# A change to a kernel

A Trainium2 kernel in raw Bass. Each change is traced through the code before it is run; then its result is given, and at the end why.

## The inputs

The reference program's inputs, by name, type and shape:

~~~text
L0_attn_x: float32 [4, 256, 256]
L0_attn_Wq: float32 [256, 256]
L0_attn_bq: float32 [256]
L0_attn_Wk: float32 [256, 256]
L0_attn_bk: float32 [256]
L0_attn_Wv: float32 [256, 256]
L0_attn_bv: float32 [256]
L0_attn_Wo: float32 [256, 256]
L0_attn_bo: float32 [256]
L0_ffn_router_weight: float32 [64, 256]
L0_ffn_gate_up_proj: float32 [64, 256, 192]
L0_ffn_down_proj: float32 [64, 96, 256]
L0_c: float32 [4, 256]
L0_wmod: float32 [256, 1536]
~~~

## The kernel

This version passes the check below. Parts that the changes do not touch are left out, as marked.

~~~python
import concourse.bass as bass
from concourse import mybir
from contextlib import ExitStack
def adaln_moe_program(nc, x, wqkvT, bias, woT, routerT, gate_up, down, cond, wmod,
                      rope, consts, token_ids, token_row, out):
    FP32, BF16, FP16 = mybir.dt.float32, mybir.dt.bfloat16, mybir.dt.float16
    I32, U32, FP32R = mybir.dt.int32, mybir.dt.uint32, mybir.dt.float32r
    ACT, ALU, AX = mybir.ActivationFunctionType, mybir.AluOpType, mybir.AxisListType
    B, S, H = x.shape
    P = 128
    TPB = S // P
    HC = H // P
    NH = 16
    D = H // NH
    E, _, GU = gate_up.shape
    I = GU // 2
    K = 8
    CAP = 128
    TOK = B * S
    SLOTS = E * CAP
    ROW = H + 4
    NACC = 3
    RING = 16
    SPREAD = tuple(range(8, 58, 7))
    OWN = SPREAD + tuple(range(E - 4, E))
    ADDED = tuple(e for e in range(E) if e not in OWN)
    NADD = len(ADDED)
    NPICK = len(OWN)
    NSPREAD = len(SPREAD)
    QUARTER = TOK // 4
    LOW_BITS = 12
    CUTS = 4
    ACCROWS = TOK + CAP
    EW = HC * (GU + 1) + H
    EARLY = 32
    GRP = 8
    SCALE = 1.0 / float(D) ** 0.5
    EPS = 1e-5
    FAR = -3.0e38
    BIGSLOT = 2 * SLOTS
    NEG = 2 * NH
    BEHIND = (6, 7)
    SCATTERED = K * (B * TPB - 1) - len(BEHIND)
    slot_rows = nc.dram_tensor("slot_rows", [SLOTS, ROW], FP32, kind="Internal").ap()
    sums = [nc.dram_tensor(f"sum{a}", [ACCROWS, H], FP32, kind="Internal").ap() for a in range(NACC)]
    mod_dram = nc.dram_tensor("mod_rows", [B, 2 * H], FP32, kind="Internal").ap()
    ctx = ExitStack()
    with ctx:
        def sb(name, shape, dt=FP32):
            return ctx.enter_context(nc.sbuf_tensor(name, shape, dt))
        def sem(name):
            return ctx.enter_context(nc.semaphore(name))
# ... lines 53 to 63 left out
        NXE = 8
# ... lines 65 to 91 left out
        SC = TPB * S - P
        scratch = region(arena, EARLY * EW, E * EW)
        last_probs = scratch([3, 512])
        v_aug = scratch([TPB, NH, 32])
        qT = scratch([NH // 2, S], FP16)
        last_att = scratch([512])
        att_tok = scratch([TPB, H])
# ... lines 99 to 111 left out
        rope1 = scratch([TPB, 2 * H])
        q_split = scratch([TPB, NH, 4, D], FP16)
        k_split = scratch([TPB, NH, 4, D], FP16)
        wqkv_sb = scratch([HC, 3 * H])
        AFTER_PV = 5
        AFTER_O = 8
        AFTER_RESIDUAL = 11
        AFTER_QK = 19
        ANYTIME = 28
        at = EARLY * EW + 3 * 512 + TPB * NH * 32
        before = region(arena, at, at + NH * S // 4)
        bias_p = before([3, P], BF16, parts=4 * H // P)
        at += NH * S // 4 + 512
        before = region(arena, at, at + TPB * H)
        bias_f = before([2, P], parts=4 * H // P)
        at += TPB * H + 2 * HC * S + HC * H + 3 * H
        before = region(arena, at, at + 2 * 4 * SC)
        wmod_sb = before([HC, 6 * H])
        early = region(stage, 0, stage.shape[1])
        rope_sb = sb("rope_sb", [P, TPB, 2, D])
        kz = sb("kz", [P, NH, S], FP16)
        kz_part = [kz[:, 2 * n:2 * n + 2, :].bitcast(FP32).rearrange("p a d -> p (a d)") for n in range(8)]
        ye_ring = [ye_more[:, n, :] for n in range(5)] + kz_part[4:8] + kz_part[0:4]
        ye_ring += [rows[:, t, 0:H] for t in range(TPB)] + [zero_row[:, 0:H]]
        sent = early([2, TPB, ROW])
        sent_idx = early([2, TPB, K], U32)
        rows2 = early([TPB, ROW])
        slot_idx2 = early([TPB, K], U32)
        ident16 = early([P], FP16)
        identb = early([P], BF16)
        maskb = early([P], BF16)
        maskTb = early([P], BF16)
        prefixb = early([P], BF16)
        onesb = sb("onesb", [P, P], BF16)[:, :]
        pickb = early([NH, P], BF16)
        ones3 = early([P], BF16, parts=3)
        bias3 = early([4 * H], BF16, parts=3)
        condT = sb("condT", [P, 4, HC, B])
        modT = sb("modT", [P, 4, B])
        modT2 = sb("modT2", [P, 4, B])
        stats = sb("stats", [P, B * TPB, 6])
        mv1 = sb("mv1", [P, B * TPB, 2])
        neg_mean = sb("neg_mean", [P, B * TPB])
        dump = h2T
        rs1 = sb("rs1", [P, 4, B * TPB])
        mv2 = sb("mv2", [P, TPB, 2])
        rs2 = sb("rs2", [P, 4, TPB])
        rmax = sb("rmax", [P, TPB, NH])
        negr = early([TPB, NH])
        neg2 = early([TPB, 2, NH], BF16)
        negT = early([TPB + 1, P], BF16)
        rden = sb("rden", [P, TPB, NH])
        logit = early([TPB, E])
        logit_rep = early([TPB, E])
        top8 = sb("top8", [P, TPB, K])
        exp8 = sb("exp8", [P, TPB, K])
        sum8 = sb("sum8", [P, TPB])
        sel = early([TPB, E], BF16)
        seen = early([TPB + 1, E], BF16)
        code = early([2, TPB, E])
        code8 = sb("code8", [P, TPB, K])
        slot_idx = sb("slot_idx", [P, TPB, K], U32)
        bank = [ctx.enter_context(nc.psum_tensor(f"bank{i}", [P, 512], FP32)) for i in range(8)]
        bank16 = [b[:, :].bitcast(FP16) for b in bank]
        bankb = [b[:, :].bitcast(BF16) for b in bank]
        s_c = sem("consts_loaded")
        s_rt = sem("rope_and_tokens_loaded")
        s_m = sem("wmod_loaded")
        s_x0 = sem("first_x_loaded")
        s_x = sem("x_loaded")
        s_w2 = sem("wo_and_router_loaded")
        s_w = sem("attn_weights_loaded")
        s_bias = sem("bias_loaded")
# ... lines 185 to 221 left out
        a_kT = sem("kT_ready")
        p_s1 = sem("scores_for_max")
        v_max = sem("max_taken")
        v_neg = sem("neg_max_split")
        p_negT = sem("neg_max_T")
        a_negT = sem("neg_max_T_ready")
# ... lines 228 to 233 left out
        p_attT = sem("attT_in_bank")
        a_attT = sem("attT_ready")
# ... lines 236 to 295 left out
        def picked(n, c0, c1):
            return own[n][:, c0:c1]
        def own_high(n):
            return own[n][:, TOK:TOK + H]
        def own_low(n):
            return own[n][:, TOK + H:TOK + 2 * H]
        def sum_of(i):
            return i % NACC
        def adds_before(i, a):
            return sum(1 for n in range(i) if sum_of(n) == a)
        fold_order = sorted(range(NACC), key=lambda a: max(i for i in range(NADD) if sum_of(i) == a))
        whole = fold_order[0]
        def late_bank(b, t):
            return bank[b + t][:, 0:H] if b == B - 1 else bank[b][:, t * H:(t + 1) * H]
        ALL = range(TPB)
        chunks = [(g, 0, 4, 0) for g in range(4)] + [(g, i0, 2, 1) for g in range(4) for i0 in (0, 2)]
        def back_bank(what, alt):
            return bank[{"attT": (6, 3), "o": (7, 1, 0), "h2T": (0, 2), "router": (7, 1)}[what][alt]]
        def probs_last(n):
            return last_probs[:, n % 3, :]
        def tiles(ts):
            return slice(ts[0], ts[-1] + 1)
        def own_rows(b):
            return isinstance(b, int) and b == B - 2
        def rows_of(b):
            return rows2 if own_rows(b) else rows
        def slots_of(b):
            return slot_idx2 if own_rows(b) else slot_idx
        def wait_rows_free(eng, b):
            eng.wait_ge(g_free, (1, 2, 1, 3)[b] if isinstance(b, int) else b + 1)
        def router_column(k, e0, e1):
            c = k * (GU + 1) + GU
            return expert_w[:, e0:e1, c:c + 1]
        def router_entries(k, e0, e1):
            return router_sb[:, k, e0:e1].rearrange("p (e o) -> p e o", o=1)
        r2 = rope2.rearrange("p (t h) -> p t h", t=TPB)
        def rope_part(t, n):
            return (rope1[:, t, n * H:(n + 1) * H].rearrange("p (h o d) -> p h o d", h=NH, o=1)
                    .broadcast_to([P, NH, 2, D]))
        block = ctx.enter_context(nc.Block())
        def linker(eng, chain):
            n = [0]
            def link(ins):
                n[0] += 1
                ins.then_inc(chain, 1)
                eng.wait_ge(chain, n[0])
            def clear():
                eng.sem_clear(chain)
                n[0] = 0
            return link, clear
# ... lines 346 to 365 left out
            def load_experts(e0, n, s):
                some = bass.ds(e0, n)
                for k in range(HC):
                    sp.dma_start(expert_w[:, some, k * (GU + 1):k * (GU + 1) + GU],
                                 gate_up[some, k * P:(k + 1) * P, :].rearrange("e p f -> p e f")).then_inc(s, 16)
                sp.dma_start(expert_w[0:I, some, HC * (GU + 1):EW],
                             down[some, :, :].rearrange("e i h -> i e h")).then_inc(s, 16)
            sp.wait_ge(s_zero, 1)
            def fill_slots(n):
                sp.dma_start(slot_rows[n * 1024:(n + 1) * 1024, :].rearrange("(e c) r -> c e r", c=CAP),
                             zero_row[:, None, :].broadcast_to([P, 8, ROW])).then_inc(s_fill, 16)
# ... lines 377 to 401 left out
            def load_slots(i, j, first):
                e = GRP * i + j
                if not first:
                    sp.wait_ge(v_meta, e - GRP + 1)
                    sp.wait_ge(p_xeT, e - GRP + 1)
                sp.dma_start(xe[:, j, :], slot_rows.rearrange("(e c) r -> c e r", c=CAP)[:, e, :]).then_inc(xe_ld[j], 16)
# ... lines 408 to 414 left out
            def load_eight(i):
                for j in range(GRP):
                    load_slots(i, j, False)
# ... lines 418 to 438 left out
        def _(pool):
# ... lines 440 to 451 left out
            def fresh_rows(b):
                r = rows_of(b)
                nc.gpsimd.memset(r[:, :, H + 3:H + 4], 0.0)
                return nc.gpsimd.tensor_copy(r[:, :, H + 2:H + 3].bitcast(I32),
                                             tok[:, TPB * b:TPB * (b + 1)].rearrange("p (t o) -> p t o", o=1))
# ... lines 457 to 480 left out
            def beside_last_attention(n):
                c = B - 1
                if n in (4, 5, 6, 7, 8, 9):
                    pool.wait_ge(p_s2, 12 * c + 1 + n)
                elif n == 10:
                    pool.wait_ge(p_pv, 4 * c + 8)
                elif n == 12:
                    pool.wait_ge(p_attT, B + 1)
                elif n == 14:
                    pool.wait_ge(p_o, B + 1)
            def beside(b, n):
# ... lines 492 to 515 left out
                elif n == 14 and b < B - 3:
                    pool.wait_ge(v_sel, it)
                elif n == 15 and b < B - 3:
                    pool.wait_ge(v_max, 12 * it + 10)
            def scatter(b):
# ... lines 521 to 529 left out
                for t in range(TPB):
                    pool.wait_ge(v_slot, TPB * b + t + 1)
                    for k in range(K):
                        if b < B - 2:
                            beside(b, K * t + k)
                        elif b == B - 2:
                            beside_last_attention(K * t + k)
                        pool.indirect_dma_start(
                            slot_rows, bass.IndirectOffsetOnAxis(ap=idx[:, t, k:k + 1], axis=0),
                            src[:, t, :], None, bounds_check=last_slot,
                            oob_is_err=False).then_inc(g_scat, 16)
                        if b < B - 2 and (t, k) == (0, 0):
                            fresh_rows((1, B - 1)[b]).then_inc(g_free, 1)
            def scatter_last(t, k, signal):
                pool.indirect_dma_start(
                    slot_rows, bass.IndirectOffsetOnAxis(ap=slots_of(B - 1)[:, t, k:k + 1], axis=0),
                    rows_of(B - 1)[:, t, :], None, bounds_check=last_slot, oob_is_err=False).then_inc(signal, 16)
# ... lines 547 to 551 left out
            for k in range(K):
                if k not in BEHIND:
                    scatter_last(0, k, g_scat)
            pool.wait_ge(a_rows, B + 1)
# ... lines 556 to 560 left out
            def add_expert(i, e):
                a = sum_of(i)
                pool.wait_ge(v_ye, e + 1)
                where = bass.IndirectOffsetOnAxis(ap=meta[:, 2, e:e + 1].bitcast(U32), axis=0)
                if adds_before(i, a):
                    pool.wait_ge(added[a], 16 * adds_before(i, a))
                    pool.indirect_dma_start(sums[a], where, ye_ring[i % RING], None,
                                            compute_op=ALU.add).then_inc(added[a], 16)
                else:
                    pool.indirect_dma_start(sums[a], where, ye_ring[i % RING], None).then_inc(added[a], 16)
# ... lines 571 to 573 left out
        def _(act):
# ... lines 575 to 578 left out
            def rstd_guess(rs):
                link(nc.scalar.activation(rs[:, 1, :], rs[:, 0, :], ACT.Ln))
                return nc.scalar.activation(rs[:, 2, :], rs[:, 1, :], ACT.Exp, scale=-0.5)
            act.wait_ge(v_var1, 1)
            rstd_guess(rs1[:, :, 0:TPB]).then_inc(a_rs1, 1)
            act.wait_ge(v_modT, 1)
            def front(it):
                act.wait_ge(p_xnT, it + 1)
                for k in range(HC):
                    nc.scalar.activation(h1T[:, k, :], bank[3][:, k * S:(k + 1) * S], ACT.Identity,
                                         bias=modT[:, k, bass.ts(it, 1)], scale=modT[:, 2 + k, bass.ts(it, 1)]).then_inc(a_h1T, 1)
            def high(it, t):
                act.wait_ge(v_rope, TPB * it + t + 1)
                nc.scalar.activation(q_split[:, t, :, 0:2, :], rope_part(t, 0), ACT.Copy).then_inc(a_hi, 1)
                nc.scalar.activation(k_split[:, t, :, 0::2, :], rope_part(t, 1), ACT.Copy).then_inc(a_hi, 1)
            def softmax(b, it):
                n = 0
                for g in range(4):
                    if g >= 2:
                        act.wait_ge(p_pv, 4 * b + g - 1)
                    for part in range(3):
                        act.wait_ge(p_s2, 12 * b + n + 1)
                        dst = probT[:, g % 2, part * 512:(part + 1) * 512]
                        nc.scalar.activation(dst, bank[4 + n % 3][:, :], ACT.Exp, scale=SCALE).then_inc(a_exp, 1)
                        n += 1
                    if it is not None and g in (1, 2):
                        high(it, g - 1)
                    if g >= 2:
                        half = g - 2
                        act.wait_ge(p_pv, 4 * b + 2 * half + 2)
                        nc.scalar.activation(att_sb[:, half, :], bank[7][:, :], ACT.Copy).then_inc(a_att, 1)
            def v_copy(it):
                act.wait_ge(p_v, TPB * (it + 1))
                nc.scalar.activation(v_aug[:, :, :, 0:D], bank[3][:, :].rearrange("p (t h d) -> p t h d", t=TPB, h=NH),
                                     ACT.Copy).then_inc(a_vaug, 1)
            def k_copy(it, t):
                act.wait_ge(p_qkT, 4 * it + 2 * t + 2)
                src = bank16[(0, 3)[t]].rearrange("p (g q) -> p g q", q=P)
                for half in range(2):
                    r = slice(64 * half, 64 * half + 64)
                    nc.scalar.activation(kz[r, half::2, t * P:(t + 1) * P], src[r, :, :], ACT.Copy).then_inc(a_kT, 1)
            def att_copy(ts, n, alt):
                act.wait_ge(p_attT, n)
                q = slice(ts[0] * P, (ts[-1] + 1) * P)
                nc.scalar.activation(attT[:, :, q], back_bank("attT", alt)[:, :].rearrange("p (k q) -> p k q", k=HC)[:, :, q],
                                     ACT.Copy).then_inc(a_attT, 1)
            def rstd(ts, n):
                act.wait_ge(v_x2, n)
                rstd_guess(rs2[:, :, tiles(ts)]).then_inc(a_rs2, 1)
            def h2_normalise(b, ts, n):
                act.wait_ge(v_nm, n)
                for t in ts:
                    nc.scalar.activation(r2[:, t, :], x_sb[:, TPB * b + t, :], ACT.Identity, bias=rs2[:, 1, t:t + 1],
                                         scale=rs2[:, 3, t:t + 1]).then_inc(a_xn2, 1)
            def h2_copy(b, ts, n, alt):
                act.wait_ge(p_h2T, n)
                q = slice(ts[0] * P, (ts[-1] + 1) * P)
                for k in range(HC):
                    src = back_bank("h2T", alt)[:, k * S:(k + 1) * S]
                    nc.scalar.activation(h2T[:, k, q], src[:, q], ACT.Identity, bias=modT2[:, k, bass.ds(b, 1)],
                                         scale=modT2[:, HC + k, bass.ds(b, 1)]).then_inc(a_h2T, 1)
            def rows_copy(b, ts, n, alt):
                act.wait_ge(p_rows, n)
                wait_rows_free(act, b)
                src = back_bank("h2T", alt)[:, :].rearrange("p (t h) -> p t h", t=TPB)
                nc.scalar.activation(rows_of(b)[:, tiles(ts), 0:H], src[:, tiles(ts), :], ACT.Copy).then_inc(a_rows, 1)
            def exp_sums(b, ts, n):
                act.wait_ge(v_top, n)
                for t in ts:
                    nc.scalar.activation(exp8[:, t, :], top8[:, t, :], ACT.Exp, bias=rows_of(b)[:, t, H:H + 1],
                                         accum_out=sum8[:, t:t + 1]).then_inc(a_sum, 1)
            def negs(it):
                act.wait_ge(p_negT, it + 1)
                neg = bankb[0][0:NEG, 0:S].rearrange("p (t q) -> p t q", t=TPB)
                nc.scalar.activation(negT[0:NEG, 0:TPB, :], neg, ACT.Copy).then_inc(a_negT, 1)
                nc.scalar.activation(negT[0:NEG, TPB, :], neg[:, 1, :], ACT.Copy).then_inc(a_negT, 1)
            def statistics(n0, n1):
                for n in range(n0, n1):
                    link(nc.scalar.activation(dump[:, n % TPB, :], x_sb[:, n, :], ACT.Identity, scale=1.0 / H,
                                              accum_out=mv1[:, n, 0:1]))
                link(nc.scalar.activation(neg_mean[:, n0:n1], mv1[:, n0:n1, 0], ACT.Copy, scale=-1.0 / float(H) ** 0.5))
                for n in range(n0, n1):
                    last = nc.scalar.activation(dump[:, n % TPB, :], x_sb[:, n, :], ACT.Square, scale=1.0 / float(H) ** 0.5,
                                                bias=neg_mean[:, n:n + 1], accum_out=mv1[:, n, 1:2])
                    if n < n1 - 1:
                        link(last)
                last.then_inc(a_stat, 1)
# ... lines 666 to 669 left out
            rstd_guess(rs1[:, :, TPB:2 * TPB]).then_inc(a_rs1, 1)
            high(0, 0)
            high(0, 1)
            act.wait_ge(g_csts, 1)
            v_copy(0)
# ... lines 675 to 683 left out
            def last_exp(n):
                if n >= 3:
                    act.wait_ge(p_pv, 4 * (B - 1) + (n - 2 if n < 8 else 5 + (n - 7) // 2))
                act.wait_ge(p_s2, 12 * (B - 1) + n + 1)
                nc.scalar.activation(probs_last(n), bank[1 + n % 2 if n < 4 else 4 + n % 3][:, :], ACT.Exp,
                                     scale=SCALE).then_inc(a_exp, 1)
            def last_att_copy(t):
                act.wait_ge(p_pv, 4 * (B - 1) + 4 * (t + 1))
                if t:
                    act.wait_ge(p_attq, TPB * (B - 1) + t)
                nc.scalar.activation(last_att, bank[(3, 2)[t]][:, :], ACT.Copy).then_inc(a_att, 1)
            def last_negs(t):
                act.wait_ge(p_negT, B + t)
                neg = bankb[(3, 0)[t]][0:NEG, t * P:(t + 1) * P]
                for slot in ((0,), (1, TPB))[t]:
                    nc.scalar.activation(negT[0:NEG, slot, :], neg, ACT.Copy).then_inc(a_negT, 1)
# ... lines 700 to 772 left out
            def high_of_own(n):
                act.wait_ge(v_cut, n + 1)
                nc.scalar.activation(own_high(n), own_cut[:, n % CUTS, :], ACT.Copy).then_inc(a_high, 1)
# ... lines 776 to 782 left out
        def _(pe):
            mm = nc.tensor.matmul
            def keep_warm(n, idle=bank[0]):
                for _ in range(n):
                    mm(idle[:, :], onesb, onesb[:, None, :].broadcast_to([P, 4, P]), start=True, stop=True)
# ... lines 788 to 797 left out
            def mod_columns(n0, n1):
                pe.wait_ge(s_m, 16)
                for n in range(n0, n1):
                    c = (n - 4 + HC) % (4 * HC)
                    for k in range(HC):
                        last = mm(bank[7][:, c * B:(c + 1) * B], wmod_sb[:, k, n * P:(n + 1) * P], condT[:, 3, k, :],
                                  start=k == 0, stop=k == HC - 1)
                last.then_inc(p_mod, 1)
            def mod_transpose():
                pe.wait_ge(v_mod, 1)
                nc.tensor.transpose(bank[7][0:B * 2 * HC, P:2 * P], gates.rearrange("p b n -> p (b n)"),
                                    ident).then_inc(p_modR, 1)
            def front(it):
                if not isinstance(it, int) or it > 0:
                    pe.wait_ge(a_kT, 2 * TPB * it)
                pe.wait_ge(v_xn, it + 1)
                for t in range(TPB):
                    for k in range(HC):
                        last = nc.tensor.transpose(bank[3][:, k * S + t * P:k * S + (t + 1) * P],
                                                   xn[:, t, k * P:(k + 1) * P], ident)
                last.then_inc(p_xnT, 1)
            def qkv(it, t, what=(0, 1)):
                pe.wait_ge(a_h1T, HC * (it + 1))
                for n in what:
                    dst, c0, c1 = ((bank[1 + t][:, :], 0, 2 * H), (bank[3][:, t * H:(t + 1) * H], 2 * H, 3 * H))[n]
                    for k in range(HC):
                        mm(dst, h1T[:, k, t * P:(t + 1) * P], wqkv_sb[:, k, c0:c1], start=k == 0, stop=False)
                    if isinstance(it, int) and it == 0 and t == 0:
                        pe.wait_ge(s_b3, 48)
                    mm(dst, ones3, bias3[:, c0:c1], start=False, stop=True).then_inc((p_qkv, p_v)[n], 1)
            def split_transposes(it, t):
                pe.wait_ge(v_split, TPB * it + t + 1)
                if t == 1:
                    pe.wait_ge(a_vaug, it + 1)
                for src, bk in ((q_split, (1, 2)[t]), (k_split, (0, 3)[t])):
                    flat = src[:, t, :, :, :].rearrange("p h a c -> p (h a c)")
                    for g in range(NH // 2):
                        last = nc.tensor.transpose(bank16[bk][:, g * P:(g + 1) * P], flat[:, g * P:(g + 1) * P], ident16)
                    last.then_inc(p_qkT, 1)
            def scores_for_max(it, n0, n1, b):
                for n in range(n0, n1):
                    g, i0, nh, qt = chunks[n]
                    if n in (0, 4):
                        pe.wait_ge(v_qT, TPB * it + qt + 1)
                        pe.wait_ge(a_kT, 2 * (TPB * it + qt + 1))
                    heads = groups[g][i0:i0 + nh]
                    bk = bank[4 + n % 3]
                    if n >= 3:
                        pe.wait_ge(v_max, 12 * it + n - 2)
                    w = (qt + 1) * P
                    view = bk[:, 0:len(heads) * w].rearrange("p (h k) -> p h k", k=w)
                    mm(view[:, :, w - P:w], identb, maskb[:, None, :].broadcast_to([P, len(heads), P]),
                       start=True, stop=False, skip_group_check=True)
                    for i, h in enumerate(heads):
                        last = mm(view[:, i, :], qT[:, h // 2, qt * P:(qt + 1) * P], kz[:, h, 0:w],
                                  start=False, stop=i == len(heads) - 1, skip_group_check=True)
                    last.then_inc(p_s1, 1)
            def neg_transposes(it):
                pe.wait_ge(v_neg, it + 1)
                if not isinstance(it, int) or it > 0:
                    pe.wait_ge(a_rows, it)
                for t in range(TPB):
                    last = nc.tensor.transpose(bankb[0][0:NEG, t * P:(t + 1) * P],
                                               neg2[:, t, :, :].rearrange("p c h -> p (c h)"), identb)
                last.then_inc(p_negT, 1)
            def corner(view, n):
                mm(view[:, :, 0:NEG], identb, maskTb[:, None, 0:NEG].broadcast_to([P, n, NEG]),
                   start=False, stop=False, skip_group_check=True)
# ... lines 866 to 904 left out
            def att_transposes(b):
                pe.wait_ge(a_att, 2 * b + 2)
                for t in range(TPB):
                    for g in range(4):
                        last = nc.tensor.transpose(bank[4 + t][:, g * P:(g + 1) * P],
                                                   att_sb[:, g // 2, (g % 2) * S + t * P:(g % 2) * S + (t + 1) * P], ident)
                    last.then_inc(p_attq, 1)
            def out_transposes(b, ts, alt):
                for t in ts:
                    pe.wait_ge(v_att, TPB * b + t + 1)
                    for k in range(HC):
                        last = nc.tensor.transpose(back_bank("attT", alt)[:, k * S + t * P:k * S + (t + 1) * P],
                                                   att_tok[:, t, k * P:(k + 1) * P], ident)
                last.then_inc(p_attT, 1)
            def o_proj(ts, n, alt, signal=p_o):
                pe.wait_ge(a_attT, n)
                for t in ts:
                    dst = back_bank("o", alt)[:, t * H:(t + 1) * H]
                    for k in range(HC):
                        mm(dst, attT[:, k, t * P:(t + 1) * P], wo_sb[:, k, :], start=k == 0, stop=False)
                    last = mm(dst, ones3, bias3[:, 3 * H:4 * H], start=False, stop=True)
                last.then_inc(signal, 1)
            def h2_transposes(b, ts, n, alt):
                for t in ts:
                    pe.wait_ge(a_xn2, TPB * b + t + 1)
                    for k in range(HC):
                        last = nc.tensor.transpose(back_bank("h2T", alt)[:, k * S + t * P:k * S + (t + 1) * P],
                                                   r2[:, t, k * P:(k + 1) * P], ident)
                last.then_inc(p_h2T, 1)
            def rows_transposes(ts, alt):
                for t in ts:
                    for k in range(HC):
                        last = nc.tensor.transpose(back_bank("h2T", alt)[:, t * H + k * P:t * H + (k + 1) * P],
                                                   h2T[:, k, t * P:(t + 1) * P], ident)
                last.then_inc(p_rows, 1)
            def router(ts, n, alt):
                pe.wait_ge(a_h2T, HC * n)
                for t in ts:
                    for k in range(HC):
                        last = mm(back_bank("router", alt)[:, t * E:(t + 1) * E], h2T[:, k, t * P:(t + 1) * P],
                                  router_sb[:, k, :], start=k == 0, stop=k == HC - 1)
                last.then_inc(p_log, 1)
            def ranks(ts, n, alt):
                pe.wait_ge(v_sel, n)
                for t in ts:
                    dst = back_bank("router", alt)[:, 256 + t * E:256 + (t + 1) * E]
                    mm(dst, prefixb, sel[:, t, :], start=True, stop=False)
                    last = mm(dst, onesb, seen[:, t, :], start=False, stop=True)
                last.then_inc(p_cum, 1)
            def one_round(it):
                b = it - 1
                attend(b)
                split_transposes(it, 0)
                att_transposes(b)
                split_transposes(it, 1)
                out_transposes(b, ALL, 0)
                scores_for_max(it, 0, 2, b)
                o_proj((0,), it, 2, p_o_front)
                o_proj((1,), it, 0)
                front(it + 1)
                scores_for_max(it, 2, 5, b)
                qkv(it + 1, 0, (0,))
                scores_for_max(it, 5, 6, b)
                qkv(it + 1, 0, (1,))
                scores_for_max(it, 6, 7, b)
                h2_transposes(b, ALL, it, 0)
                scores_for_max(it, 7, 9, b)
                router(ALL, it, 0)
                rows_transposes(ALL, 0)
                scores_for_max(it, 9, 11, b)
                qkv(it + 1, 1, (0,))
                ranks(ALL, it, 0)
                scores_for_max(it, 11, 12, b)
                qkv(it + 1, 1, (1,))
                neg_transposes(it)
            def last_scores(n):
                g, t, kt = (n, 0, 0) if n < 4 else ((n - 4) // 2, 1, n % 2)
                if 2 <= n < 4:
                    pe.wait_ge(a_exp, 12 * (B - 1) + n - 1)
                elif n >= 7:
                    pe.wait_ge(a_exp, 12 * (B - 1) + n - 2)
                view = bank[1 + n % 2 if n < 4 else 4 + n % 3][:, :].rearrange("p (h q) -> p h q", q=P)
                for i, h in enumerate(groups[g]):
                    mm(view[:, i, :], kz[:, h, kt * P:(kt + 1) * P], qT[:, h // 2, t * P:(t + 1) * P],
                       start=i == 0, stop=False, skip_group_check=True)
                    if t == kt and i == 0:
                        corner(view, 4)
                    last = mm(view[:, i, :], pickb[:, h, :], negT[:, t + kt, :],
                              start=False, stop=i == 3, skip_group_check=True)
                last.then_inc(p_s2, 1)
            def last_values(t, g):
                pe.wait_ge(a_exp, 12 * (B - 1) + (g + 1 if t == 0 else 2 * g + 6))
                for kt in range(t + 1):
                    slot = probs_last(g if t == 0 else 4 + 2 * g + kt)
                    for i, h in enumerate(groups[g]):
                        last = mm(bank[(3, 2)[t]][32 * i:32 * i + 32, g * P:(g + 1) * P], v_aug[:, kt, h, :],
                                  slot[:, i * P:(i + 1) * P], start=kt == 0, stop=kt == t, skip_group_check=True)
                last.then_inc(p_pv, 1)
            def last_att_transposes(t):
                pe.wait_ge(a_att, 2 * (B - 1) + t + 1)
                for g in range(4):
                    last = nc.tensor.transpose(bank[(1, 5)[t]][:, g * P:(g + 1) * P],
                                               last_att[:, g * P:(g + 1) * P], ident)
                last.then_inc(p_attq, 1)
            def last_neg_transposes(t):
                pe.wait_ge(v_neg, B + t)
                if t == 1:
                    pe.wait_ge(a_rows, B - 1)
                nc.tensor.transpose(bankb[(3, 0)[t]][0:NEG, t * P:(t + 1) * P],
                                    neg2[:, t, :, :].rearrange("p c h -> p (c h)"), identb).then_inc(p_negT, 1)
            def last_round():
                it, b = B - 1, B - 2
# ... lines 1017 to 1020 left out
                out_transposes(b, ALL, 0)
                scores_for_max(it, 0, 2, b)
                o_proj((0,), it, 0, p_o_front)
                o_proj((1,), it, 1)
                scores_for_max(it, 2, 5, b)
                keep_warm(6)
                scores_for_max(it, 5, 7, b)
                h2_transposes(b, ALL, it, 0)
                scores_for_max(it, 7, 8, b)
                last_neg_transposes(0)
                router(ALL, it, 0)
                scores_for_max(it, 8, 9, b)
                pe.wait_ge(a_negT, TPB * (B - 1) + 1)
                last_scores(0)
                last_scores(1)
                rows_transposes(ALL, 0)
                scores_for_max(it, 9, 10, b)
                ranks(ALL, it, 0)
                last_scores(2)
                last_values(0, 0)
                last_scores(3)
                last_values(0, 1)
                scores_for_max(it, 10, 11, b)
                last_values(0, 2)
                scores_for_max(it, 11, 12, b)
                last_values(0, 3)
                last_neg_transposes(1)
# ... lines 1048 to 1192 left out
        def _(dve):
            link, clear = linker(dve, vch)
            V = nc.vector
            V.memset(onesb, 1.0).then_inc(v_ones, 1)
            dve.wait_ge(a_tanh, 1)
            link(V.scalar_tensor_tensor(condT[:, 2, :, :], condT[:, 1, :, :], 1.0, condT[:, 0, :, :], ALU.add, ALU.mult))
            V.tensor_scalar(condT[:, 3, :, :], condT[:, 2, :, :], 0.5, None, ALU.mult).then_inc(v_silu, 1)
            def statistics(n0, n1):
                for n in range(n0, n1):
                    link(V.bn_stats(stats[:, n, :], x_sb[:, n, :]))
                for n in range(n0, n1):
                    link(V.bn_aggr(mv1[:, n, :], stats[:, n, :]))
                V.tensor_scalar(rs1[:, 0, n0:n1], mv1[:, n0:n1, 1], EPS, None, ALU.add).then_inc(v_var1, 1)
            def refine(rs):
                link(V.scalar_tensor_tensor(rs[:, 1, :], rs[:, 2, :], -0.5, rs[:, 2, :], ALU.mult, ALU.mult))
                link(V.tensor_tensor(rs[:, 1, :], rs[:, 1, :], rs[:, 0, :], ALU.mult))
                link(V.scalar_tensor_tensor(rs[:, 3, :], rs[:, 1, :], 1.5, rs[:, 2, :], ALU.add, ALU.mult))
            dve.wait_ge(s_x0, 16)
            statistics(0, TPB)
            dve.wait_ge(a_rs1, 1)
            refine(rs1[:, :, 0:TPB])
            def modulation_front():
                dve.wait_ge(p_modT, 1)
                modv = bank[4][:, 0:4 * B].rearrange("p (n b) -> p n b", b=B)
                link(V.tensor_copy(modT[:, 0:2, :], modv[:, 0:2, :]))
                V.tensor_scalar(modT[:, 2:4, :], modv[:, 2:4, :], 1.0, None, ALU.add).then_inc(v_modT, 1)
            def modulation_columns():
                dve.wait_ge(p_mod, 2)
                cols = bank[7][:, 0:B * 4 * HC].rearrange("p (n b) -> p n b", b=B)
                link(V.tensor_copy(modT2[:, 0:HC, :], cols[:, 2 * HC:3 * HC, :]))
                link(V.tensor_scalar(modT2[:, HC:2 * HC, :], cols[:, 3 * HC:4 * HC, :], 1.0, None, ALU.add))
                g = gates
                link(V.tensor_copy(g, bank[7][:, 0:B * 2 * HC].rearrange("p (n b) -> p b n", b=B)))
                link(V.tensor_scalar(mod_t[:, 0, :, :], g, 0.0, 2.0, ALU.is_ge, ALU.mult))
                link(V.tensor_scalar(mod_t[:, 0, :, :], mod_t[:, 0, :, :], 1.0, None, ALU.subtract))
                link(V.scalar_tensor_tensor(mod_t[:, 1, :, :], g, -1.0, g, ALU.mult, ALU.max))
                V.scalar_tensor_tensor(g, mod_t[:, 1, :, :], 0.25, mod_t[:, 0, :, :], ALU.max,
                                       ALU.mult).then_inc(v_mod, 1)
            def normalise(it):
                for t in range(TPB):
                    n = TPB * it + t
                    ins = V.tensor_scalar(xn[:, t, :], x_sb[:, n, :], mv1[:, n, 0:1], rs1[:, 3, bass.ts(n, 1)],
                                          ALU.subtract, ALU.mult)
                    if t == TPB - 1:
                        ins.then_inc(v_xn, 1)
                    else:
                        link(ins)
            def rope_tile(it, t):
                dve.wait_ge(p_qkv, TPB * it + t + 1)
                qk = bank[1 + t][:, :]
                pairs = qk.rearrange("p (m i two) -> p m i two", i=D // 2, two=2)
                r2 = rope2.rearrange("p (m i two) -> p m i two", i=D // 2, two=2)
                heads = 2 * NH
                cos = rope_sb[:, t, 0, None, :].broadcast_to([P, heads, D])
                sin = rope_sb[:, t, 1, :].rearrange("p (i two) -> p i two", two=2)
                link(V.tensor_tensor(rope1[:, t, :].rearrange("p (m d) -> p m d", d=D),
                                     qk.rearrange("p (m d) -> p m d", d=D), cos, ALU.mult))
                for o in range(2):
                    link(V.tensor_tensor(r2[:, :, :, o], pairs[:, :, :, 1 - o],
                                         sin[:, None, :, o].broadcast_to([P, heads, D // 2]), ALU.mult))
                V.tensor_tensor(rope1[:, t, :], rope1[:, t, :], rope2, ALU.add).then_inc(v_rope, 1)
                dve.wait_ge(v_rope, TPB * it + t + 1)
            def low(it, t):
                dve.wait_ge(a_hi, 2 * (TPB * it + t + 1))
                link(V.tensor_tensor(q_split[:, t, :, 2:4, :], rope_part(t, 0), q_split[:, t, :, 0:2, :], ALU.subtract))
                V.tensor_tensor(k_split[:, t, :, 1::2, :], rope_part(t, 1), k_split[:, t, :, 0::2, :],
                                ALU.subtract).then_inc(v_split, 1)
            def q_copy(it, t):
                dve.wait_ge(p_qkT, 4 * it + 2 * t + 1)
                src = bank16[(1, 2)[t]].rearrange("p (g q) -> p g q", q=P)
                V.tensor_copy(qT[:, :, t * P:(t + 1) * P], src).then_inc(v_qT, 1)
            def maxima(it, n0, n1):
                for n in range(n0, n1):
                    g, i0, nh, qt = chunks[n]
                    par, half = g // 2, g % 2
                    dve.wait_ge(p_s1, 12 * it + n + 1)
                    w = (qt + 1) * P
                    src = bank[4 + n % 3][:, 0:nh * w].rearrange("p (h k) -> p h k", k=w)
                    h0 = par + 8 * half + 2 * i0
                    V.tensor_reduce(rmax[:, qt, h0:h0 + 2 * nh - 1:2], src, AX.X, ALU.max).then_inc(v_max, 1)
            def split_maxima(it, ts=range(TPB)):
                dve.wait_ge(v_max, 12 * it + (12 if ts[-1] else 4))
                a = slice(ts[0], ts[-1] + 1)
                link(V.tensor_scalar(negr[:, a, :], rmax[:, a, :], -1.0, None, ALU.mult))
                link(V.tensor_copy(neg2[:, a, 0, :], negr[:, a, :]))
                V.tensor_tensor(neg2[:, a, 1, :], negr[:, a, :], neg2[:, a, 0, :], ALU.subtract).then_inc(v_neg, 1)
            def attention_out(b, ts, banks):
                for t in ts:
                    dve.wait_ge(p_attq, TPB * b + t + 1)
                    src = bank[banks[t]][:, :].rearrange("p (m c) -> p m c", c=32)
                    link(V.reciprocal(rden[:, t, :], src[:, :, D]))
                    dst = att_tok[:, t, :].rearrange("p (m par d) -> p par m d", par=2, d=D)
                    V.tensor_tensor(dst, src[:, :, 0:D].rearrange("p (par m) d -> p par m d", par=2),
                                    rden[:, t, :].rearrange("p (par m o) -> p par m o", par=2, o=1).broadcast_to([P, 2, NH // 2, D]),
                                    ALU.mult).then_inc(v_att, 1)
            def residual(b, ts, n, alt):
                dve.wait_ge(p_o, n)
                dve.wait_ge(s_mb, 48)
                for_all = tiles(ts)
                xb = x_sb[:, bass.ds(TPB * b + ts[0], len(ts)), :]
                link(V.tensor_tensor(r2[:, for_all, :], back_bank("o", alt)[:, :].rearrange("p (t h) -> p t h", t=TPB)[:, for_all, :],
                                     mrow(b, ts), ALU.mult))
                link(V.tensor_tensor(xb, xb, r2[:, for_all, :], ALU.add))
                for t in ts:
                    link(V.bn_stats(stats[:, t, :], x_sb[:, TPB * b + t, :]))
                for t in ts:
                    link(V.bn_aggr(mv2[:, t, :], stats[:, t, :]))
                V.tensor_scalar(rs2[:, 0, for_all], mv2[:, for_all, 1], EPS, None, ALU.add).then_inc(v_x2, 1)
            def residual_by_tile(b, n, banks):
                dve.wait_ge(s_mb, 48)
                for t, done in ((0, p_o_front), (1, p_o)):
                    dve.wait_ge(done, n)
                    xt = x_sb[:, bass.ds(TPB * b + t, 1), :]
                    rt = r2[:, t:t + 1, :]
                    ot = back_bank("o", banks[t])[:, t * H:(t + 1) * H].rearrange("p (t h) -> p t h", t=1)
                    link(V.tensor_tensor(rt, ot, gaB[:, bass.ds(b, 1), :], ALU.mult))
                    link(V.tensor_tensor(xt, xt, rt, ALU.add))
                    link(V.bn_stats(stats[:, t, :], x_sb[:, TPB * b + t, :]))
                for t in ALL:
                    link(V.bn_aggr(mv2[:, t, :], stats[:, t, :]))
                V.tensor_scalar(rs2[:, 0, :], mv2[:, :, 1], EPS, None, ALU.add).then_inc(v_x2, 1)
            def finish_rstd(ts, n):
                a = tiles(ts)
                dve.wait_ge(a_rs2, n)
                refine(rs2[:, :, a])
                V.scalar_tensor_tensor(rs2[:, 1, a], mv2[:, a, 0], -1.0, rs2[:, 3, a], ALU.mult, ALU.mult).then_inc(v_nm, 1)
            def picks(b, ts, n, alt):
                a = tiles(ts)
                wait_rows_free(dve, b)
                dve.wait_ge(p_log, n)
                lg = back_bank("router", alt)[:, 0:TPB * E].rearrange("p (t e) -> p t e", t=TPB)
                if not isinstance(n, int):
                    link(V.tensor_copy(logit[:, a, :], lg[:, a, :]))
                    lg = logit
                for t in ts:
                    link(V.max(top8[:, t, :], lg[:, t, :]))
                for t in ts:
                    link(V.match_replace(logit_rep[:, t, :], top8[:, t, :], lg[:, t, :], FAR))
                last = V.tensor_tensor(sel[:, a, :], lg[:, a, :], logit_rep[:, a, :], ALU.not_equal)
                if len(ts) == TPB:
                    link(last)
                    last = V.tensor_tensor(seen[:, 1, :], seen[:, 0, :], sel[:, 0, :], ALU.add)
                last.then_inc(v_sel, 1)
                V.tensor_scalar(rows_of(b)[:, a, H:H + 1], top8[:, a, 0:1], -1.0, None, ALU.mult).then_inc(v_top, 1)
                dve.wait_ge(v_sel, n)
                if ts == (0,):
                    link(V.tensor_tensor(seen[:, 1, :], seen[:, 0, :], sel[:, 0, :], ALU.add))
                base = cst[:, None, 4 * P + NH:4 * P + NH + E].broadcast_to([P, len(ts), E])
                link(V.tensor_tensor(code[:, 1, a, :], sel[:, a, :], base, ALU.mult))
            def slots(b, ts, n, alt):
                a = tiles(ts)
                dve.wait_ge(p_cum, n)
                rank = back_bank("router", alt)[:, 256:256 + TPB * E].rearrange("p (t e) -> p t e", t=TPB)[:, a, :]
                link(V.scalar_tensor_tensor(code[:, 0, a, :], rank, -1.0, code[:, 1, a, :], ALU.mult, ALU.add))
                V.scalar_tensor_tensor(code[:, 0, a, :], rank, float(CAP), code[:, 0, a, :], ALU.is_le, ALU.mult).then_inc(v_rank, 1)
                dve.wait_ge(v_rank, n + 1)
                if len(ts) == TPB:
                    link(V.tensor_tensor(seen[:, 0, :], seen[:, TPB - 1, :], sel[:, TPB - 1, :], ALU.add))
                for t in ts:
                    link(V.max(code8[:, t, :], code[:, 0, t, :]))
                dve.wait_ge(a_sum, TPB * b + ts[-1] + 1)
                link(V.reciprocal(rows_of(b)[:, a, H + 1], sum8[:, a]))
                for t in ts:
                    V.tensor_scalar(slots_of(b)[:, t, :], code8[:, t, :], -1.0, float(BIGSLOT), ALU.mult, ALU.add).then_inc(v_slot, 1)
            def n_chain():
                return chain_count[0]
            chain_count = [0]
            plain_link, plain_clear = link, clear
            def link(ins):
                chain_count[0] += 1
                plain_link(ins)
            def clear():
                chain_count[0] = 0
                plain_clear()
            def mrow(b, ts):
                ga = last_ga if isinstance(b, int) and b == B - 1 else gaB[:, bass.ts(b, 1), :]
                return ga.broadcast_to([P, len(ts), H])
            normalise(0)
            modulation_front()
            V.memset(seen[:, :, :], 0.0).then_inc(v_rank, 1)
# ... lines 1373 to 1375 left out
            dve.wait_ge(s_c, 16)
            dve.wait_ge(s_rt, 32)
            rope_tile(0, 0)
            rope_tile(0, 1)
            low(0, 0)
            low(0, 1)
            q_copy(0, 0)
            dve.wait_ge(a_rs1, 2)
            refine(rs1[:, :, TPB:2 * TPB])
            normalise(1)
            q_copy(0, 1)
            maxima(0, 0, 4)
            modulation_columns()
            dve.wait_ge(a_stat, 2)
            V.tensor_scalar(rs1[:, 0, 2 * TPB:], mv1[:, 2 * TPB:, 1], EPS, None, ALU.add).then_inc(v_var1, 1)
            maxima(0, 4, 12)
            split_maxima(0)
            dve.wait_ge(a_rs1, 3)
            refine(rs1[:, :, 2 * TPB:])
            def one_round(it):
                b = it - 1
                rope_tile(it, 0)
                rope_tile(it, 1)
                low(it, 0)
                low(it, 1)
                normalise(it + 1)
                q_copy(it, 0)
                attention_out(b, ALL, (4, 5))
                q_copy(it, 1)
                maxima(it, 0, 2)
                residual_by_tile(b, it, (2, 0))
                maxima(it, 2, 3)
                finish_rstd(ALL, it)
                maxima(it, 3, 9)
                picks(b, ALL, it, 0)
                maxima(it, 9, 12)
                split_maxima(it)
                slots(b, ALL, it, 0)
            def last_joined_round():
                it, b = B - 1, B - 2
                rope_tile(it, 0)
                rope_tile(it, 1)
                low(it, 0)
                low(it, 1)
                q_copy(it, 0)
                attention_out(b, ALL, (4, 5))
                q_copy(it, 1)
                maxima(it, 0, 2)
                residual_by_tile(b, it, (0, 1))
                maxima(it, 2, 3)
                finish_rstd(ALL, it)
                maxima(it, 3, 4)
                split_maxima(it, (0,))
                maxima(it, 4, 7)
                picks(b, ALL, it, 0)
                slots(b, ALL, it, 0)
                maxima(it, 7, 12)
                split_maxima(it, (1,))
            with dve.Fori(1, B - 1) as it:
                clear()
# ... lines 1436 to 1451 left out
            def expert_steps(s):
                j, first, last_ = s % GRP, s < GRP, s >= E
                if not last_:
                    dve.wait_ge(xe_ld[j], 16 * (s // GRP) + 16)
                    V.tensor_copy(meta[:, 0:3, s:s + 1],
                                  xe[:, j, H:H + 3].rearrange("p (c o) -> p c o", o=1)).then_inc(v_meta, 1)
                if not (first and j < 1) and not (last_ and j > 0):
                    q = (j - 1) % GRP
                    gu = bank[2 + q % 2]
                    dve.wait_ge(a_w, s)
                    if not (first and j < 3):
                        dve.wait_ge(p_hidT, s - 2)
                    link(V.scalar_tensor_tensor(hid0[:, q % 2, :], tanhg[:, q % 2, :], 1.0, gu[:, 0:I], ALU.add, ALU.mult))
                    V.scalar_tensor_tensor(hid[:, q % 2, :], hid0[:, q % 2, :], 0.5, gu[:, I:GU],
                                           ALU.mult, ALU.mult).then_inc(v_hid, 1)
                if not (first and j < 3):
                    e, q = s - 3, (j - 3) % GRP
                    dve.wait_ge(p_ye, e + 1)
# ... lines 1470 to 1478 left out
                    V.tensor_scalar(dst, bank[6 + q % 2][:, 0:H], gatew[:, q:q + 1], meta[:, 1, e:e + 1],
                                    ALU.mult, ALU.mult).then_inc(v_ye, 1)
            def token_of_slot(n):
                e = OWN[n]
                dve.wait_ge(v_meta, e + 1)
                link(V.tensor_copy(token_f[:, n:n + 1], meta[:, 2, e:e + 1].bitcast(I32)))
            def pick_tokens(n, c0, c1):
                if n == 0:
                    dve.wait_ge(s_tr, 64)
                V.tensor_scalar(picked(n, c0, c1), token_sb[:, c0:c1], token_f[:, n:n + 1], None,
                                ALU.is_equal).then_inc(v_pick, (c1 - c0) // QUARTER)
            def cut_of_own(n):
                dve.wait_ge(v_ye, OWN[n] + 1)
                if n >= CUTS:
                    dve.wait_ge(a_high, n - CUTS + 1)
                V.tensor_tensor(own_cut[:, n % CUTS, :].bitcast(I32), own_ye[:, n % CUTS, :].bitcast(I32),
                                mask.broadcast_to([P, H]), ALU.bitwise_and).then_inc(v_cut, 1)
            def low_of_own(n):
                dve.wait_ge(v_cut, n + 1)
                V.tensor_tensor(own_low(n), own_ye[:, n % CUTS, :], own_cut[:, n % CUTS, :],
                                ALU.subtract).then_inc(v_low, 1)
            link(V.memset(mask, -(1 << LOW_BITS)))
            for s in range(E + 3):
# ... lines 1502 to 1519 left out
            def add_sum(b, a):
                dve.wait_ge(sum_ld[a][b], 16)
                return V.tensor_tensor(part[:, whole, b, :, :], part[:, whole, b, :, :], part[:, a, b, :, :], ALU.add)
            def add_late(b):
                dve.wait_ge(p_late, b + 1)
                return V.tensor_tensor(part[:, whole, b, :, :], part[:, whole, b, :, :],
                                       bank[b][:, :].rearrange("p (t h) -> p t h", t=TPB), ALU.add)
            def out_rows(b):
                return x_sb[:, TPB * b:TPB * b + TPB, :]
            def gated(b):
                s0 = part[:, whole, b, :, :]
                link(V.tensor_tensor(s0, s0, gbB[:, b:b + 1, :].broadcast_to([P, TPB, H]), ALU.mult))
                return V.tensor_tensor(out_rows(b), out_rows(b), s0, ALU.add)
            def gated_late(b):
                dve.wait_ge(p_late, b + 1)
                for t in range(TPB):
                    link(V.tensor_tensor(late_t[:, t, :], late_bank(b, t), gbB[:, b, :], ALU.mult))
                return V.tensor_tensor(out_rows(b), out_rows(b), late_t[:, :, :], ALU.add)
# ... lines 1538 to 1552 left out
def kernel(**inputs):
# ... lines 1554 to 1558 left out
    B, S, H = a["attn_x"].shape
    D, P, E, CAP = 16, 128, a["ffn_router_weight"].shape[0], 128
# ... lines 1561 to 1594 left out
    args = [nc.dram_tensor(f"in_{n}", v.shape, mybir.dt.from_np(v.dtype), kind="ExternalInput").ap()
            for n, v in arrays.items()]
    args.append(nc.dram_tensor("out_y", (B, S, H), mybir.dt.float32, kind="ExternalOutput").ap())
# ... lines 1598 to 1601 left out
~~~

## The check

Each version is built for the chip and then run in the instruction-level simulator with its race detector on. The run must end, and the outputs must be finite and agree with the reference within bounds. A version can fail by a data race, a semaphore race, a deadlock, NaN or inf, wrong values, a read of memory that it has not written, or a refusal by the build. The simulator fills memory that was never written with NaN and refuses most reads of bytes that still belong to an earlier tile. The race detector takes semaphore waits and drains, with what follows from them, as order. Queue order serves between TensorE's matmuls and transposes, except in the row-tile case below; on another engine it does not order a compute instruction's write after an earlier compute instruction's read, whatever the distance. It also counts as data races, when nothing orders them, two engines on one PSUM bank and 32-partition quadrant, reads included; two matmuls from different row tiles of one tiling mode into one bank and quadrant; and two Pool instructions in which different Q7 cores both read or both write the same 16 partitions, the cores being counted from each operand's start partition. A wait on an engine's compute instruction covers its earlier compute instructions. Most reads of SBUF or PSUM bytes last written under another tensor's name are refused, padding included.

## Change 1, to the kernel above

~~~diff
--- before.py
+++ after.py
@@ -157,7 +157,6 @@
         mv2 = sb("mv2", [P, TPB, 2])
         rs2 = sb("rs2", [P, 4, TPB])
         rmax = sb("rmax", [P, TPB, NH])
-        negr = early([TPB, NH])
         neg2 = early([TPB, 2, NH], BF16)
         negT = early([TPB + 1, P], BF16)
         rden = sb("rden", [P, TPB, NH])
@@ -601,8 +600,10 @@
                         dst = probT[:, g % 2, part * 512:(part + 1) * 512]
                         nc.scalar.activation(dst, bank[4 + n % 3][:, :], ACT.Exp, scale=SCALE).then_inc(a_exp, 1)
                         n += 1
-                    if it is not None and g in (1, 2):
-                        high(it, g - 1)
+                    if g == 1:
+                        high(it, 0)
+                    elif g == 3:
+                        high(it, 1)
                     if g >= 2:
                         half = g - 2
                         act.wait_ge(p_pv, 4 * b + 2 * half + 2)
@@ -958,20 +959,20 @@
                 att_transposes(b)
                 split_transposes(it, 1)
                 out_transposes(b, ALL, 0)
-                scores_for_max(it, 0, 2, b)
+                scores_for_max(it, 0, 3, b)
                 o_proj((0,), it, 2, p_o_front)
                 o_proj((1,), it, 0)
                 front(it + 1)
-                scores_for_max(it, 2, 5, b)
+                scores_for_max(it, 3, 5, b)
                 qkv(it + 1, 0, (0,))
                 scores_for_max(it, 5, 6, b)
                 qkv(it + 1, 0, (1,))
                 scores_for_max(it, 6, 7, b)
                 h2_transposes(b, ALL, it, 0)
-                scores_for_max(it, 7, 9, b)
+                scores_for_max(it, 7, 10, b)
                 router(ALL, it, 0)
                 rows_transposes(ALL, 0)
-                scores_for_max(it, 9, 11, b)
+                scores_for_max(it, 10, 11, b)
                 qkv(it + 1, 1, (0,))
                 ranks(ALL, it, 0)
                 scores_for_max(it, 11, 12, b)
@@ -1273,9 +1274,9 @@
             def split_maxima(it, ts=range(TPB)):
                 dve.wait_ge(v_max, 12 * it + (12 if ts[-1] else 4))
                 a = slice(ts[0], ts[-1] + 1)
-                link(V.tensor_scalar(negr[:, a, :], rmax[:, a, :], -1.0, None, ALU.mult))
-                link(V.tensor_copy(neg2[:, a, 0, :], negr[:, a, :]))
-                V.tensor_tensor(neg2[:, a, 1, :], negr[:, a, :], neg2[:, a, 0, :], ALU.subtract).then_inc(v_neg, 1)
+                link(V.tensor_scalar(neg2[:, a, 0, :], rmax[:, a, :], -1.0, None, ALU.mult))
+                V.scalar_tensor_tensor(neg2[:, a, 1, :], rmax[:, a, :], -1.0, neg2[:, a, 0, :],
+                                       ALU.mult, ALU.subtract).then_inc(v_neg, 1)
             def attention_out(b, ts, banks):
                 for t in ts:
                     dve.wait_ge(p_attq, TPB * b + t + 1)
@@ -1397,18 +1398,18 @@
                 rope_tile(it, 0)
                 rope_tile(it, 1)
                 low(it, 0)
+                normalise(it + 1)
                 low(it, 1)
-                normalise(it + 1)
                 q_copy(it, 0)
                 attention_out(b, ALL, (4, 5))
                 q_copy(it, 1)
-                maxima(it, 0, 2)
+                maxima(it, 0, 3)
                 residual_by_tile(b, it, (2, 0))
-                maxima(it, 2, 3)
+                maxima(it, 3, 4)
                 finish_rstd(ALL, it)
-                maxima(it, 3, 9)
+                maxima(it, 4, 10)
                 picks(b, ALL, it, 0)
-                maxima(it, 9, 12)
+                maxima(it, 10, 12)
                 split_maxima(it)
                 slots(b, ALL, it, 0)
             def last_joined_round():
~~~

### Trace

1. The diff, in order:
 - `negr` (`early([TPB, NH])`, 32 fp32, 128 bytes) is removed; later `early` buffers move down.
 - ACT `softmax`: `high(it, 0)` stays at g=1, `high(it, 1)` moves from g=2 to g=3, and the `it is not None` test goes. Touches q_split, k_split, v_rope, a_hi.
 - PE `one_round`: score chunk 2 moves ahead of both `o_proj` calls and `front`; chunk 9 moves ahead of `router` and `rows_transposes`. Touches banks 4 to 6, p_s1.
 - DVE `split_maxima`: two instructions instead of three, on rmax and neg2.
 - DVE `one_round`: `normalise(it + 1)` moves between the two `low` calls; `maxima` ranges become 0-3, 3-4, 4-10, 10-12.

2. Removal of `negr`. The printed uses are all inside `split_maxima`, and all are replaced. The shift is 128 bytes, so 4-byte starts stay aligned. `region` is partly left out, but space only shrinks.

3. `split_maxima`. Does the bf16 pair keep its value? The first instruction writes `neg2[:, a, 0, :]` as bf16 of -rmax, just as the copy of `negr` did. The second computes rmax * -1 minus the high part, in fp32 internally. Negation is exact, so the low part is unchanged. Both inputs are SBUF on 128 partitions, legal for VectorE. The `link` waits for the first instruction before the second reads its output, which matters because the Trainium skill (VectorE) says the DRAIN does not make a same-engine read-after-write safe. The wait on v_max 12*it+12 (or +4 for tile 0) covers rmax.

4. neg2 is now written by the first instruction. Could PE still read the previous round's neg2? `neg_transposes` of the previous round signals p_negT, ACT `negs` copies it, and the corresponding scores and exps lead to `att_transposes` and p_attq, which `attention_out` waits on in this round, ahead of `split_maxima`. `attend` is left out, yet its printed counterpart `last_scores` consumes negT. No new opening is visible.

5. `high(it, 1)` at g=3. It waits on v_rope 2*it+2. For it=1 that is 4, given by DVE `rope_tile(1, 1)`, which needs only p_qkv 4 from the preceding round. DVE then waits in `low(it, 0)` for a_hi 2*(2*it+1)=6, met at g=1, and in `low(it, 1)` for 8, met at g=3. PE `split_transposes(it, 0)` needs only v_split 3, and `split_transposes(it, 1)` comes after `att_transposes`. ACT in g=3 needs p_pv 4*b+2 and the scores, neither of which depends on DVE's low part. No cycle appears. Calls with it=None would lie in left-out lines; they cannot be judged.

6. `normalise(it + 1)` earlier. It writes xn. Has PE finished `front(it)`? `rope_tile(it, 0)` waited on p_qkv, whose matmuls waited on a_h1T, which followed p_xnT. The read is over. v_xn comes at it+2 as before, and `front(it + 1)` waits for it. This closes.

7. Chunk 9 moved on PE. It goes to bank 4+9%3=4 and waits v_max 12*it+7, the maximum of chunk 6, which DVE takes in `maxima(it, 4, 10)` before `picks`. DVE's chunk 9 waits p_s1 12*it+10, now issued before `router`. Then `picks` waits p_log it. PE chunk 10 waits v_max +8 and chunk 11 waits +9, both already taken. `ranks` waits v_sel it from `picks`. No cycle.

8. Chunk 2 on PE. New order: `out_transposes(b, ALL, 0)`, chunks 0, 1, 2, then `o_proj`. Banks: chunk 0 in 4, chunk 1 in 5, chunk 2 in 4+2=6. `back_bank("attT", 0)` is `(6, 3)[0]`, also bank 6. So `out_transposes` fills bank 6 with attT and chunk 2 overwrites it from `mm(view[:, :, w - P:w], identb, ... start=True`. With nh=4 and w=128 it covers all 512 columns.

9. Who reads bank 6 between? ACT `att_copy`: `act.wait_ge(p_attT, n)` then `attT[...]` from `back_bank("attT", alt)`, then_inc a_attT. What orders chunk 2 after that read? In `scores_for_max`, n=2 is not in (0, 4) and not >= 3, so it has no wait of its own. Chunk 0 waits on v_qT 2*it+1 and a_kT 2*(2*it+1). For it=1 these are v_qT 3 and a_kT 6.

10. Does either imply the attT read? v_qT 3 comes from `q_copy(it, 0)`, which DVE issues before `attention_out(b)`, itself the producer of the out_transposes input; it proves nothing about the later copy. PE's v_att wait is likewise before the transposes. a_kT 6 is the second copy of `k_copy(it, 0)`, which needs only p_qkT 4*it+2, met by `split_transposes(it, 0)`, ahead of the att transposes. It would cover `att_copy` only if ACT issued `att_copy` before `k_copy(it, 0)`; ACT's `one_round` is left out. With that order chunk 0 itself would stand behind the attT copy.

11. The old position: `o_proj((0,), it, 2, p_o_front)` does `pe.wait_ge(a_attT, n)` first, and chunk 2 came after it. That wait was the printed line that freed bank 6. `last_round` still has `scores_for_max(it, 0, 2, b)`, both `o_proj`, then 2 to 5, the same bank-6 split. The change passes this wait for it=1 to B-2.

12. Consequence: PE writes bank 6 while ACT reads it, on the same quadrants. The Trainium skill (PSUM) gives this as a bank collision, and says the chip neither arbitrates nor stalls. Even without a same-cycle overlap, the write after read is unordered. On DVE, `maxima(it, 0, 3)` waits p_s1 12*it+3 and merely reads chunk 2; it neither orders the ACT copy nor blocks.

13. Weighing. No deadlock shows in steps 5 to 7, and step 3's arithmetic holds. The bank 6 overwrite of step 8 has no printed order against `att_copy`, and is met in the first joined round, before wrong attT values could reach an output. The forecast is a data race on PSUM bank 6 between chunk 2's matmuls and ACT's copy of attT. The remaining doubt is ACT's unseen order of `k_copy(it, 0)` and `att_copy`.

Verdict before the run: it fails with a data race (chance of passing: 9 in 100).

### Result

The version failed with a data race.

~~~text
PsumBankConflict: PSUM bank conflict (core 0): Activation READ(bank6) and the earlier PE WRITE(bank6) both use PSUM bank 6, partitions 0-31, and nothing orders them: the earlier instruction is PE instruction #314 and engine Activation is only synchronized with PE instructions through #299.
Prior Instruction I-2430 :  PE Matmult out=[dt.float32@bank6_set+384:[[512, 128], [1, 128]]] in=[dt.float16@kz_set+1792:[[4096, 128], [1, 128]], dt.float16@arena_set+46976:[[82176, 128], [1, 128]]] start_tensor_calc=False stop_tensor_calc=True tile_size=(128, 128) tile_position=(0, 0)  update:S[scores_for_max]++1
Current Instruction I-995 : ACT Activation wait:S[attT_in_bank]>=R[Activation_Activation___fori_897_i_snap_900] out=[dt.float32@arena_set+25152:[[41088, 128], [1, 512]]] in=[dt.float32@bank6_set:[[512, 128], [1, 512]], 0, 1, 0] func=ActivationFunctionType.Copy  update:S[attT_ready]++1
~~~

## Trying a fix

Steps 8 to 12 found this. The write at bank6+384 is the fourth head of chunk 2; the read is `att_copy`. PE #299 ends `out_transposes`; chunks 0, 1 and 2, five matmuls each, make #300 to #314. Chunk 2 needs `a_attT` at `it` first; chunk 9 stays moved.

~~~diff
--- before.py
+++ after.py
@@ -960,5 +960,7 @@
                 split_transposes(it, 1)
                 out_transposes(b, ALL, 0)
-                scores_for_max(it, 0, 3, b)
+                scores_for_max(it, 0, 2, b)
+                pe.wait_ge(a_attT, it)
+                scores_for_max(it, 2, 3, b)
                 o_proj((0,), it, 2, p_o_front)
                 o_proj((1,), it, 0)
~~~

PE now holds chunk 2 until ACT's copy out of bank 6 is complete, using the same count that `o_proj` already awaits. That copy needs only `p_attT`, signalled before chunk 0, so the earlier wait brings no new dependency. Chunk 2 stays ahead of both projections, matching `maxima(it, 0, 3)`. The remaining risk is a second fault hidden by the first, above all an overlay touched by the 128-byte shift after `negr` or the earlier write of `xn`, whose placement is left out. Chance of passing: 82 in 100.

The patched version passed the check.

The run confirms that waiting on `a_attT` before chunk 2 removes the race; the patched version was not run on a chip. The patch cures the fault: chunk 2 now waits until `att_copy` is complete, and it stays ahead of both projections. The forecast's "needs only `p_attT`" is too narrow: the copy also stands behind ACT's earlier work, partly left out, and chunk 2 does gain a dependency. No other hunk was tested alone.

## Why change 1 failed

The deciding rule, from the check and the Trainium skill's PSUM page, is that two engines on one bank and quadrant must be ordered. Before the change, the wait at the head of `o_proj` protected bank 6, since chunk 2 came after it. A chip is exposed too: the page gives `PSUM_COLLISION` with wrong read data, and an early overwrite would also lose attT. How often the two accesses would meet on a chip was not measured.

The trace in hindsight. The forecast was right, by the real cause. Steps 8 to 11 decided it. Step 10 left open whether ACT's unseen order put `att_copy` before `k_copy(it, 0)`, which would have covered chunk 0 and all after it; the message settles that the two accesses are unordered. Step 5 left calls with `it=None` unjudged, and step 4 rested partly on the unseen `attend`; the patched version passed with both of those edits in place.

To carry over. When a matmul group is moved earlier on PE past another call, compute its PSUM bank, find every access to that bank by another engine that must come first, and check that a wait still ahead of the group covers it. The wait that covered it before may stand inside a call that the group now precedes, as here.
